# A change to a kernel

A Trainium2 kernel in raw Bass. Each change is traced through the code before it is run; then its result is given, and at the end why.

## The inputs

The reference program's inputs, by name, type and shape:

~~~text
x: float32 [64, 128, 128]
ctx_512: float32 [64, 120, 64]
L0_xattn_Wq: float32 [128, 128]
L0_xattn_Wkv: float32 [256, 64]
L0_xattn_Wo: float32 [128, 128]
L0_ffn_Wr: float32 [8, 128]
L0_ffn_br: float32 [8]
L0_ffn_W1: float32 [8, 512, 128]
L0_ffn_b1: float32 [8, 512]
L0_ffn_W2: float32 [8, 128, 512]
L0_ffn_b2: float32 [8, 128]
L1_xattn_ln1_g: float32 [128]
L1_xattn_ln1_b: float32 [128]
L1_xattn_ln2_g: float32 [128]
L1_xattn_ln2_b: float32 [128]
L1_xattn_a1_wq: float32 [16, 128, 32]
L1_xattn_a1_wk: float32 [16, 128, 32]
L1_xattn_a1_wv: float32 [16, 128, 32]
L1_xattn_a1_li1_w: float32 [512, 128]
L1_xattn_a1_li1_b: float32 [128]
L1_xattn_a1_lnx_g: float32 [128]
L1_xattn_a1_lnx_b: float32 [128]
L1_xattn_a1_lny_g: float32 [128]
L1_xattn_a1_lny_b: float32 [128]
L1_xattn_a1_ln3_g: float32 [128]
L1_xattn_a1_ln3_b: float32 [128]
L1_xattn_a1_li2_w: float32 [128, 512]
L1_xattn_a1_li2_b: float32 [512]
L1_xattn_a1_li3_w: float32 [512, 128]
L1_xattn_a1_li3_b: float32 [128]
L1_xattn_a2_wq: float32 [16, 128, 32]
L1_xattn_a2_wk: float32 [16, 64, 32]
L1_xattn_a2_wv: float32 [16, 64, 32]
L1_xattn_a2_li1_w: float32 [512, 128]
L1_xattn_a2_li1_b: float32 [128]
L1_xattn_a2_lnx_g: float32 [128]
L1_xattn_a2_lnx_b: float32 [128]
L1_xattn_a2_lny_g: float32 [64]
L1_xattn_a2_lny_b: float32 [64]
L1_xattn_a2_ln3_g: float32 [128]
L1_xattn_a2_ln3_b: float32 [128]
L1_xattn_a2_li2_w: float32 [128, 512]
L1_xattn_a2_li2_b: float32 [512]
L1_xattn_a2_li3_w: float32 [512, 128]
L1_xattn_a2_li3_b: float32 [128]
L1_ffn_router_w: float32 [128, 64]
L1_ffn_w1: float32 [64, 128, 128]
L1_ffn_w2: float32 [64, 64, 128]
~~~

## The kernel

This version passes the check below. Parts that the changes do not touch are left out, as marked.

~~~python
import concourse.bass as bass
from concourse import mybir
from contextlib import ExitStack
F32 = mybir.dt.float32
BF16 = mybir.dt.bfloat16
I32 = mybir.dt.int32
U32 = mybir.dt.uint32
ALU = mybir.AluOpType
ACT = mybir.ActivationFunctionType
AX = mybir.AxisListType
P = 128
TOK = 128
# ... lines 13 to 20 left out
E1, TOPK, CAP, I1 = 64, 4, 128, 64
# ... lines 22 to 31 left out
        return Unit(self.base, self.i, self.per, self.r + d)
def build_program(nc, t, out, NB=64):
    NTOK = NB * TOK
    TILES0 = NB + E0
    PAD0 = NTOK
    REGION0 = NTOK + P
    SLOTS0 = E0 * REGION0 + TILES0 * P
    SLOTS1 = E1 * CAP
    CROWS = TOPK * NTOK
    xs_d = nc.dram_tensor("xs_d", (SLOTS0, P), F32).ap()
    y0_d = nc.dram_tensor("y0_d", (NTOK, P), F32).ap()
    list0_d = nc.dram_tensor("list0_d", (SLOTS0, 1), I32).ap()
    xs1_d = nc.dram_tensor("xs1_d", (SLOTS1, P + 2), F32).ap()
    c_d = nc.dram_tensor("c_d", (CROWS, P), F32).ap()
    y127_d = nc.dram_tensor("y127_d", (E1, P), F32).ap()
    ctx = ExitStack()
    with ctx:
        def sb(name, shape, dt=F32):
            return ctx.enter_context(nc.sbuf_tensor(name, shape, dt))
        def sem(name):
            return ctx.enter_context(nc.semaphore(name))
        xres = sb("xres", [P, NB, P])
        ctx_all = sb("ctx_all", [CTX, NB + 1, LAT])
        ctx_sb = ctx_all[:, 1:NB + 1, :]
        pover = sb("pover", [P, NB, E1])
        big = sb("big", [P, 12288])
        W1X = 512 + 4 + P
        w1x0 = big[:, 0:E0 * W1X].rearrange("p (e f) -> p e f", e=E0)
        w2T0 = big[:, E0 * W1X:E0 * W1X + 4096].rearrange("p (e c d) -> p e c d", e=E0, c=4)
        w1S = big[:, 9248:9248 + 4 * W1X].rearrange("p (a f) -> p a f", a=4)
        w1_1 = big[:, 0:8192].rearrange("p (e f) -> p e f", e=E1)
        w2_1 = big[:, 8192:12288].rearrange("p (e h) -> p e h", e=E1 // 2)
        cst = sb("cst", [P, CST_WIDTH - 512])
        cst_i = sb("cst_i", [P, CSTI_WIDTH], I32)
        ident = cst[:, 0:128]
        ones32 = cst[:, 128:160]
        iota64 = cst[:, 160:224]
        slot0 = cst[:, 224:232]
        kmask = cst[:, 232:236]
        neghalf = cst[:, 236:237]
        tilenum = cst[0:1, 238:238 + TILES0]
        dimcol = cst[:, 318:446].rearrange("p (g m) -> p g m", g=NG)
        kone = cst[:, 446:450]
        qmask = cst[:, 450:452]
        padlist0 = cst_i[:, 0:128]
        padlist1 = cst_i[:, 128:256]
        tokid = cst_i[:, 256:264]
# ... lines 79 to 85 stand in the diff
        wkvT0 = big[0:LAT, 10496:10496 + 2 * P]
        woT0 = big[:, 10752:10752 + 2 * P]
        wrT0 = sb("wrT0", [P, E0])
        br0 = sb("br0", [P, E0])
        rw1 = sb("rw1", [P, E1])
        wq, wk, wv, li1, li2, li3 = ([sb(f"{n}{a}", [P, 512]) for a in (1, 2)]
                                     for n in ("wq", "wk", "wv", "li1", "li2", "li3"))
        b2c = [sb(f"b2c{a}", [P, 4]) for a in (1, 2)]
        li1b, li3b, g_ln, b_ln = ([sb(f"{n}{a}", [P, P]) for a in (1, 2)]
                                  for n in ("li1b", "li3b", "g_ln", "b_ln"))
        cols = sb("cols", [P, 2, 6])
        qT = sb("qT", [P, 2, 512])
        kbd = sb("kbd", [P, NG, 512])
        v_all = sb("vS", [P, VSLOT + 4 * VGROUP])
        vS = v_all[:, 0:1024].rearrange("p (a w) -> p a w", a=2)
        prob = sb("prob", [P, 2, 512])
        pT = sb("pT", [P, 2, 512])
        pTm = sb("pTm", [P, 2, 512])
        rd = sb("rd", [P, HEADS])
        rdx = sb("rdx", [P, 2 * P])
        rS = sb("rS", [P, 512])
        oT = sb("oT", [P, 2, 512])
        zS = sb("zS", [P, P])
        zT = sb("zT", [P, P])
        cstat = sb("cstat", [CTX, NB, 2])
        crs = sb("crs", [CTX, NB])
        yT = sb("yT", [P, P])
        cT = yT[0:LAT, 0:CTX]
        c2T = yT[:, 0:CTX]
        denT = sb("denT", [P, 512])
        yb = sb("yb", [P, 2, P])
        tmp = sb("tmp", [P, P])
        xx = sb("xx", [P, P])
        shared = sb("shared", [P, 1024])
        xxb = shared[:, 0:512].rearrange("p (u d) -> p u d", d=P)
        hT = shared[:, 512:1024]
        xo = sb("xo", [P, P])
        ss = sb("ss", [P, 2, P])
        ssa = sb("ssa", [P, P])
        ssb = zeros
        xp = sb("xp", [P, 2, P])
        z3 = sb("z3", [P, P])
        z3T = sb("z3T", [P, P])
        xnS = sb("xnS", [P, 2, P])
        xnT = sb("xnT", [P, P])
        st_h, st_x, st_c, st_3, st_n = (sb(n, [P, 10]) for n in
                                        ("st_h", "st_x", "st_c", "st_3", "st_n"))
# ... lines 133 to 180 left out
        xnR = big[:, 11008:11008 + 8 * P].rearrange("p (u d) -> p u d", d=P)
# ... lines 182 to 197 left out
        cb = [big[:, 512 * k:512 * k + 512] for k in range(RC)]
        csum2 = prob
        acc, acc2, outS = (big[:, 512 * RC + P * RC * k:512 * RC + P * RC * (k + 1)]
                           .rearrange("p (b d) -> p b d", d=P) for k in range(3))
        core = ctx.enter_context(nc.psum_tensor("core", [P, 4, 512], F32))
# ... lines 203 to 213 left out
        s_made = sem("s_made")
        s_init = sem("s_init")
        s_c0 = sem("s_c0")
# ... lines 217 to 264 left out
        s_wS = sem("s_wS")
# ... lines 266 to 274 left out
        s_w1 = sem("s_w1")
        s_xpay = sem("s_xpay")
        s_init1 = sem("s_init1")
# ... lines 278 to 288 left out
        class Work:
            def __init__(self, i, per, off, first, a, base):
# ... lines 291 to 293 left out
                self.batch = i * 2 + first
# ... lines 295 to 340 left out
        def _(sp):
# ... lines 342 to 353 left out
            sp.dma_start(br0[:, :], t["br0"].partition_broadcast(P)).then_inc(s_load0, 16)
            def load_rest():
                sp.dma_start(xres[:, FIRST:NB, :], x_v[:, FIRST:NB, :]).then_inc(s_x[1], 16)
                sp.dma_start(ctx_sb[:, FIRST:NB, :], c_v[:, FIRST:NB, :]).then_inc(s_x[1], 16)
            def load_matrices(a):
                for n, dst in (("wq", wq), ("wk", wk), ("wv", wv), ("li1", li1), ("li2", li2),
                               ("li3", li3), ("b2c", b2c)):
                    rows = LAT if (a == 1 and n in ("wk", "wv")) else P
                    sp.dma_start(dst[a][0:rows, :], t[f"{n}{a}"]).then_inc(s_load, 16)
                    if rows == LAT:
                        sp.dma_start(dst[a][LAT:P, :], t[f"{n}{a}"]).then_inc(s_load, 16)
            def load_vectors(a):
                for n, dst in (("li1b", li1b), ("li3b", li3b), ("g_ln", g_ln), ("b_ln", b_ln)):
                    sp.dma_start(dst[a][:, :], t[f"{n}{a}"].partition_broadcast(P)).then_inc(s_load, 16)
                for k, n in enumerate(("lnxg", "lnxb", "lnyg", "lnyb", "ln3g", "ln3b")):
                    rows = LAT if (a == 1 and n.startswith("lny")) else P
                    sp.dma_start(cols[0:rows, a, k:k + 1], t[f"{n}{a}"]).then_inc(s_load, 16)
                    if rows == LAT:
                        sp.dma_start(cols[LAT:P, a, k:k + 1], t[f"{n}{a}"]).then_inc(s_load, 16)
            def start_lists():
                sp.wait_ge(s_const, 80)
                sp.wait_ge(s_made, 5)
                rows = SLOTS0 // P
                list0_rows = list0_d.rearrange("(r q) o -> r (q o)", q=P)
                for at in range(0, rows, P):
                    n = min(P, rows - at)
                    sp.dma_start(list0_rows[at:at + n, :], padlist0[0:n, :]).then_inc(s_init, 16)
            xs1_v = xs1_d.rearrange("(p e) c -> p e c", e=E1)
            xs1_4 = xs1_d.rearrange("(p a e) c -> p a (e c)", a=E1 // 4, e=4)
            def start_rows1(k):
                sp.dma_start(xs1_4[:, 2 * k:2 * k + 2, :], rows1_4.unsqueeze(1).to_broadcast([P, 2, 4 * (P + 2)]))\
                    .then_inc(s_init1, 16)
            def load_experts0(k):
                if k < 8:
                    e = slice(k, k + 1)
                    sp.dma_start(w1x0[:, e, 0:512], t["w1T0"][:, e, :]).then_inc(s_ffnw, 16)
                    sp.dma_start(w2T0[:, e, :, :], t["w2T0"][:, e, :, :]).then_inc(s_ffnw, 16)
                else:
                    sp.dma_start(w1x0[:, :, 512:516], t["b10"]).then_inc(s_ffnw, 16)
                    sp.dma_start(w1x0[:, :, 516:W1X], t["b20"].partition_broadcast(P)).then_inc(s_ffnw, 16)
            c_rows = c_d.rearrange("(n p a) d -> n p (a d)", p=P, a=4)
            n_c = CROWS // (4 * P)
            def half_a(at):
                u = at(0)
                if u and u.batch == 0:
                    load_rest()
                    start_lists()
# ... lines 401 to 406 stand in the diff
                    load_vectors((u.batch - 12) // 4)
                if u and 18 <= u.batch < 34 and u.batch % 2 == 0:
                    start_rows1((u.batch - 18) // 2)
                if u and 36 <= u.batch <= 52 and u.batch % 2 == 0:
                    load_experts0((u.batch - 36) // 2)
            pipeline_a(sp, half_a)
            sp.wait_ge(s_filled, 1)
            for e in range(E0):
                at = sp.value_load(filled_i[0:1, e:e + 1], min_val=0, max_val=E0 * REGION0)
                n = 9 if e == E0 - 1 else 1
                sp.dma_start(xs_d[bass.ds(at, n * P), :].rearrange("(p a) d -> p a d", a=n),
                             zeros[:, :].unsqueeze(1).to_broadcast([P, n, P])).then_inc(s_pad, 16)
            for s in range(8):
                sp.wait_ge(s_sc[s], SC)
            sp.wait_ge(s_map, 1)
            sp.wait_ge(s_pad, 16 * E0)
            def tile_ids(i, k, more):
                j = i * RING + k
                at = sp.value_load(base_i[0:1, bass.ds(j, 1)], min_val=0, max_val=SLOTS0 - P)
                if positive(n := i * 32):
                    sp.wait_ge(s_ids[k], n)
                    sp.nop(nofuse=True)
                sp.dma_start(ids[:, j:j + 1], list0_d[bass.ds(at, P), :]).then_inc(s_ids[k], 16)
                if positive(n := j + 1 - RING):
                    sp.wait_ge(s_gt, n)
                    sp.nop(nofuse=True)
                sp.dma_start(xg[:, k, :], xs_d[bass.ds(at, P), :]).then_inc(s_ids[k], 16)
            ring_rounds(sp, TILES0, tile_ids, lambda last: None)
# ... lines 435 to 441 stand in the diff
                    if positive(n := y.b(1, -1)):
                        sp.wait_ge(s_x2, n)
# ... lines 444 to 461 stand in the diff
            def load_rows1(j):
                if positive(n := j // RING - 1):
                    sp.wait_ge(s_ysc[j % RING], SC + 16 * (TILES0 // RING + n))
                    sp.nop(nofuse=True)
                sp.dma_start(xg1[j % LOADS], xs1_v[:, j, :]).then_inc(s_rows[j % LOADS], 16)
            for j in range(LOADS):
                load_rows1(j)
            def store_last(i, k, more):
                sp.wait_ge(s_yl, i * RING + k + 1)
                sp.nop(nofuse=True)
                sp.dma_start(y127_d[bass.ds(i * RING + k, 1), :], ylast[127:128, k, :])\
                    .then_inc(s_yld[k], 16)
                if i * RING + k + LOADS < E1:
                    load_rows1(i * RING + k + LOADS)
            ring_rounds(sp, E1, store_last, lambda last: None)
            for k in range(RING):
                sp.wait_ge(s_yld[k], 16 * (E1 // RING))
            for q in range(2):
                sp.dma_start(y127[E1 * q:E1 * q + E1, :], y127_d).then_inc(s_y127d, 16)
            for k in range(RING):
                sp.wait_ge(s_ysc[k], SC + 16 * ((TILES0 + E1) // RING))
            c_v4 = c_d.rearrange("(t k) d -> t k d", k=TOPK)
            def load_c(i, k):
                if positive(n := (i * RC + k) - RC + 1):
                    sp.wait_ge(s_cs, n)
                    sp.nop(nofuse=True)
                sp.dma_start(cb[k].rearrange("p (k d) -> p k d", k=TOPK),
                             c_v4[bass.ds((i * RC + k) * P, P), :, :]).then_inc(s_cld[k], 16)
            def store_out(i, k):
                sp.wait_ge(s_fin, i * RC + k + 1)
                sp.nop(nofuse=True)
                sp.dma_start(out[bass.ds((i * RC + k) * P, P), :], outS[:, k, :])\
                    .then_inc(s_out[k], 16)
            for k in range(RC):
                load_c(0, k)
            for i in range(NB // RC - 1):
                for k in range(RC):
                    store_out(i, k)
                    load_c(i + 1, k)
            for k in range(RC):
                store_out(NB // RC - 1, k)
            for k in range(RC):
                sp.wait_ge(s_out[k], OUT + 16 * (NB // RC))
            sp.wait_ge(s_c0, 16 * n_c)
        @block.tensor
        def _(pe):
            mm, tr = nc.tensor.matmul, nc.tensor.transpose
# ... lines 509 to 518 left out
            pe.wait_ge(s_made, 6)
            pe.wait_ge(s_x[0], 32)
            def score_rows_a(u):
# ... lines 522 to 524 left out
                for k in range(2):
# ... lines 526 to 528 left out
                    for q in range(2):
                        for g in (2 * k, 2 * k + 1):
                            r = slice(32 * g, 32 * g + 32)
# ... lines 532 to 534 left out
            def score_columns_a(u):
                s = u.slot
                pe.wait_ge(s_anmT, u.n(1, 1))
                for j in range(4):
                    q = j // 2
                    for g in range(NG):
                        r = slice(32 * g, 32 * g + 32)
# ... lines 542 to 555 left out
            def half_a(at):
# ... lines 557 to 559 left out
                if h:
                    pe.wait_ge(s_z, h.n(1, 1))
                    tr(m0[:, 0:P], zS[:, :], ident)
                    tr(m0[0:LAT, P:P + CTX], ctx_sb[:, h.batch, :], ident[0:CTX, 0:CTX]).then_inc(s_ht, 1)
# ... lines 564 to 567 left out
                if t3:
                    pe.wait_ge(s_xn, t3.n(1, 1))
                    tr(m0[:, 256:384], xnR[:, t3.batch % 8, :], ident).then_inc(s_xnt, 1)
# ... lines 571 to 656 left out
            def score_rows(u):
# ... lines 658 to 662 left out
                for c in range(4):
                    for g in range(NG):
                        r = slice(32 * g, 32 * g + 32)
# ... lines 666 to 687 left out
            def score_columns(u):
                s, T = u.slot, u.T
                for c in range(4):
                    for g in range(NG):
                        r = slice(32 * g, 32 * g + 32)
# ... lines 693 to 696 left out
                for c in range(4):
                    for g in range(NG):
                        r = slice(32 * g, 32 * g + 32)
# ... lines 700 to 702 left out
            def context_products(h):
                for c in range(2):
                    for q, b in enumerate((obank, dbank)):
                        r = slice(LAT * q, LAT * q + LAT)
# ... lines 707 to 710 left out
                for q, b in enumerate((obank, dbank)):
                    r = slice(LAT * q, LAT * q + LAT)
# ... lines 713 to 715 left out
            def half_b(at):
# ... lines 717 to 733 left out
                if h:
# ... lines 735 to 738 left out
                    if h.a:
                        tr(m0[:, P:P + CTX], ctx_all[:, h.batch:h.batch + 2, :].rearrange("p b c -> p (b c)"),
                           ident[0:CTX, 0:CTX])
                        last = tr(m0[0:LAT, P:P + CTX], ctx_sb[:, h.batch, :], ident[0:CTX, 0:CTX])
# ... lines 743 to 750 left out
                    router_logits(t4, m1[:, 128:192], rw1, E1)
                if t6 and t6.a:
                    router_counts(t6, m1[:, 256:384], E1)
                if h:
                    pe.wait_ge(s_zT, h.n(1, 1))
                    if t:
                        pe.wait_ge(s_denT, t.l(1, 1))
                    if h.a:
                        project(h, dbank, wq[1], zT[:, :], TOK, s_qps)
                    else:
                        project(h, dbank, wk[0], yT[:, :], TOK, s_kps)
                if u:
                    pe.wait_ge(s_nm, u.l(1, 1))
                    mm(m0[:, 0:P], nm_up, identb[:, :], start=True, stop=True).then_inc(s_nmt, 1)
                if t2:
                    pe.wait_ge(s_z3, t2.l(1, 1))
                    tr(m0[:, 384:512], z3[:, :], ident).then_inc(s_z3t, 1)
                if u:
                    score_columns(u)
                if h:
                    if t:
                        pe.wait_ge(s_oTb, t.l(1, 1))
                    if h.a:
                        pe.wait_ge(s_q, h.n(1, 1))
                        context_products(h)
                    else:
                        project(h, obank, wq[0], zT[:, :], TOK, s_qps)
                if t4 and t4.a:
                    pe.wait_ge(s_lg, t4.gb(1, 1))
                if t6 and t6.a:
                    pe.wait_ge(s_cumr, t6.gb(1, 1))
                if t2:
                    if t3:
                        pe.wait_ge(s_sum, t3.l(1, 1))
                    pe.wait_ge(s_z3T, t2.l(1, 1))
                    for c in range(4):
                        last = mm(m1[:, c * P:(c + 1) * P], li2[t2.a][:, c * P:(c + 1) * P],
                                  z3T[:, :], start=True, stop=True)
                    last.then_inc(s_li2, 1)
                if t:
                    pe.wait_ge(s_oTb, t.l(1, 1))
                    if u:
                        pe.wait_ge(s_nmT, u.l(1, 1))
                    for g in range(4):
                        last = mm(m0[:, 0:P], oT[:, t.slot, g * P:(g + 1) * P],
                                  li1[t.a][:, g * P:(g + 1) * P], start=(g == 0), stop=(g == 3))
                    last.then_inc(s_li1, 1)
                if h and not h.a:
# ... lines 799 to 805 stand in the diff
                pe.nop(nofuse=True)
                tr(bank[4 + q][:, 0:P], glu[:, q, :], ident).then_inc(s_htr, 1)
            def over_t(u, j):
                pe.wait_ge(s_gT, u.count(1, -1))
                if positive(j):
                    pe.wait_ge(s_poT, j)
                tr(bank[1][:, P:2 * P], pover[:, 2 * j:2 * j + 2, :].rearrange("p b e -> p (b e)"), ident)\
                    .then_inc(s_pot, 1)
            def out1(u, q, i, k):
                pe.wait_ge(s_hT, u.count(1, 1))
                pe.wait_ge(s_y, u.count(1, -1))
                if positive(n := Unit(0, u.i, RING, u.r).count(1, -1)):
                    pe.wait_ge(s_yl, n)
                mm(bank[6 + q][:, 0:P], h0T[:, q, 0:P],
                   w2_1[:, bass.ds(i * (RING // 2) + k // 2, 1), :].rearrange("p o h -> p (o h)"),
                   start=True, stop=True).then_inc(s_yps, 1)
            def tile1(i, k, more):
                u = Unit(TILES0, i, RING, k)
                q = k % 2
                pe.wait_ge(s_gT, u.count(1, 1))
                pe.wait_ge(s_h, u.count(1, -1))
                mm(bank[2 + q][:, 0:P], xgT[:, q, :],
                   w1_1[:, bass.ds(i * RING + k, 1), :].rearrange("p o f -> p (o f)"),
                   start=True, stop=True).then_inc(s_hps, 1)
                if q == 1:
                    over_t(u.shift(2), i * (RING // 2) + k // 2)
                if i * RING + k + 2 < E1:
                    tokens_in(u.shift(2), q)
                if earlier(i, k, 1):
                    glu_t(u.shift(-1), 1 - q)
                if earlier(i, k, 2):
                    out1(u.shift(-2), q, i, k - 2)
            def end1(last):
                u = Unit(TILES0, last, RING, RING - 1)
                glu_t(u, 1)
                out1(u.shift(-1), 0, last, RING - 2)
                out1(u, 1, last, RING - 1)
            for k in range(2):
                tokens_in(Unit(TILES0, 0, RING, k), k)
            ring_rounds(pe, E1, tile1, end1)
            pe.wait_ge(s_y127d, 32)
            def step_c(i, k):
                u = Unit(0, i, RC, k)
                q, b = k % 2, i * RC + k
                if positive(n := u.count(1, -1)):
                    pe.wait_ge(s_acc, n)
                rows = slice(E1 * q, E1 * q + E1)
# ... lines 853 to 857 left out
        def _(act):
# ... lines 859 to 863 left out
                    act.wait_ge(s_ht, h.n(1, 1))
                    af(cT[:, :], m0[0:LAT, P:P + CTX], ACT.Copy)
                    af(zT[:, :], m0[:, 0:P], ACT.Copy).then_inc(s_zT, 1)
                if t3:
                    act.wait_ge(s_xnt, t3.n(1, 1))
                    af(xnT[:, :], m0[:, 256:384], ACT.Copy).then_inc(s_xnT, 1)
                if h:
                    act.wait_ge(s_qps, h.n(1, 1))
                    for q in range(2):
                        last = af(qT[:, h.slot, q * P:(q + 1) * P], m1[:, 0:P], ACT.Identity,
                                  bias=zeros[:, 0:1], scale=qmask[:, q:q + 1])
                    last.then_inc(s_q, 1)
                    for j in range(4):
                        last = af(kT2[:, h.slot, j * CTX:(j + 1) * CTX], m1[:, P:P + CTX], ACT.Identity,
                                  bias=kone[:, j:j + 1], scale=kmask[:, j:j + 1])
                    last.then_inc(s_k, 1)
                if u:
                    act.wait_ge(s_acols, u.n(1, 1))
                    for k in range(2):
                        dst = pTmb[k][0:CTX, :, :] if u.slot else pTb[0:CTX, 2 * k:2 * k + 2, :]
                        af(dst, core[0:CTX, 2 * k:2 * k + 2, :], ACT.Exp).then_inc(s_aexp, 1)
                if h:
                    if t:
                        act.wait_ge(s_aval, t.n(1, 1))
                    at_v = VSLOT * h.slot
                    af(v_all[0:CTX, at_v:at_v + 4 * VGROUP].rearrange("p (g w) -> p g w", g=NG)[:, :, 0:P]
                       .rearrange("p g (j c) -> p g j c", j=4)[:, :, :, 0:D0],
                       m1[0:CTX, 256:384].rearrange("p (g j d) -> p g j d", g=NG, j=4), ACT.Copy)\
                        .then_inc(s_v, 1)
            pipeline_a(act, half_a)
            def hidden0(u, q):
                act.wait_ge(s_hps, u.count(1, 1))
                if positive(n := u.count(1, -3)):
                    act.wait_ge(s_yps, n)
                for c in range(1, 4):
                    last = af(hidT[u.r % 4][:, c * P:(c + 1) * P], bank[2 + q][:, c * P:(c + 1) * P],
                              ACT.Relu, bias=w1S[:, u.r % 4, 512 + c:513 + c])
                last.then_inc(s_hT, 1)
            def weights0(j):
                e = act.value_load(etile_i[0:1, bass.ds(j, 1)], min_val=0, max_val=E0 - 1)
                if positive(j - 3):
                    act.wait_ge(s_y, j - 3)
                af(w1S[:, j % 4, :], w1x0[:, bass.ds(e, 1), :].rearrange("p o f -> p (o f)"), ACT.Copy)\
                    .then_inc(s_wS, 1)
            def tile0(i, k, more):
                hidden0(Unit(0, i, RING, k), k % 2)
                if i * RING + k + 2 < TILES0:
                    weights0(i * RING + k + 2)
            act.wait_ge(s_map, 1)
            act.wait_ge(s_ffnw, 288)
            weights0(0)
            weights0(1)
            ring_rounds(act, TILES0, tile0, lambda last: None)
            def inputs_b(h):
                act.wait_ge(s_ht, h.n(1, 1))
                if positive(n := h.l(1, 0)):
                    act.wait_ge(s_vps, n)
                if h.a:
                    af(c2T[:, :], m0[:, P:P + CTX], ACT.Identity,
                       bias=cols[:, 1, 3:4], scale=cols[:, 1, 2:3])
                else:
                    af(yT[:, :], m0[:, 0:P], ACT.Identity, bias=cols[:, 0, 3:4], scale=cols[:, 0, 2:3])
                af(zT[:, :], m0[:, 0:P], ACT.Identity, bias=cols[:, h.a, 1:2], scale=cols[:, h.a, 0:1])\
                    .then_inc(s_zT, 1)
            def half_b(at):
                u, t2, t4, t5, h = at(0), at(-2), at(-4), at(-5), at(1)
                if t4 and t4.a:
                    act.wait_ge(s_xnt, t4.gb(1, 1))
                    if h:
                        act.wait_ge(s_ht, h.n(1, 1))
                    af(xnT[:, :], m0[:, 256:384], ACT.Copy).then_inc(s_xnT, 1)
                if h:
                    inputs_b(h)
                if u:
                    af(e_warm[:, :], neghalf[:, :], ACT.Exp)
                    act.wait_ge(s_nmt, u.l(1, 1))
                    if t2:
                        act.wait_ge(s_z3t, t2.l(1, 1))
                    af(nm3T[:, :], m0[:, 0:P], ACT.Copy).then_inc(s_nmT, 1)
                if h and h.a:
                    act.wait_ge(s_qps, h.n(1, 1))
                    af(qT[:, h.slot, :], dbank[:, :], ACT.Copy).then_inc(s_q, 1)
                if h and not h.a:
                    act.wait_ge(s_kps, h.l(1, 1))
                    af(kT2[:, h.slot, :], dbank[:, :], ACT.Copy).then_inc(s_k, 1)
                if t2:
                    act.wait_ge(s_z3t, t2.l(1, 1))
                    af(z3T[:, :], m0[:, 384:512], ACT.Identity, bias=cols[:, t2.a, 5:6], scale=cols[:, t2.a, 4:5])\
                        .then_inc(s_z3T, 1)
                if u:
                    act.wait_ge(s_scoreT, u.l(1, 1))
                    if positive(n := u.l(1, 0)):
                        act.wait_ge(s_val, n)
                    for k in range(2):
                        af(pTb[0:u.T, 2 * k:2 * k + 2, :], core[0:u.T, 2 * k:2 * k + 2, :], ACT.Exp,
                           scale=SCALE).then_inc(s_pexp, 1)
                if h and h.a:
                    act.wait_ge(s_kps, h.l(1, 1))
                    act.wait_ge(s_vps, h.l(1, 1))
                    af(kT2[:, h.slot, 0:4 * CTX].rearrange("p (q w) -> p q w", q=2), pair[:, :, 0:2 * CTX],
# ... lines 964 to 1020 left out
        def _(pool):
            g_ = nc.gpsimd
            def rstd(st, added, n, rows=P, a=1.0, c=EPS):
                g_.tensor_scalar(st[0:rows, 8:9], st[0:rows, 7:8], a, c, ALU.mult, ALU.add).then_inc(added, 1)
                pool.wait_ge(added, n)
                pool.nop(nofuse=True)
                return g_.tensor_tensor(st[0:rows, 9:10], st[0:rows, 8:9], neghalf[0:rows, :], ALU.pow)
            def normalise(dst, src, st, rows=P):
                return g_.tensor_scalar(dst, src, st[0:rows, 6:7], st[0:rows, 9:10],
                                        ALU.subtract, ALU.mult)
            pool.wait_ge(s_const, 80)
            def half_a(at):
# ... lines 1033 to 1037 left out
                if t2:
                    pool.wait_ge(s_nvar, t2.n(1, 1))
                    pool.nop(nofuse=True)
                    rstd(st_n, s_nadd, t2.n(1, 1)).then_inc(s_nrstd, 1)
                    pool.wait_ge(s_nrstd, t2.n(1, 1))
                    pool.nop(nofuse=True)
                    if positive(n := t2.batch // 8 * 32):
                        pool.wait_ge(s_sc[t2.batch % 8], n)
                        pool.nop(nofuse=True)
                    if positive(n := t2.n(1, -1)):
                        pool.wait_ge(s_xnt, n)
                        pool.nop(nofuse=True)
                    normalise(xnR[:, t2.batch % 8, :], xres[:, t2.batch, :], st_n).then_inc(s_xn, 1)
                if t5:
                    if t5.off == 0 and isinstance(t5.i, int):
                        pool.wait_ge(s_init, 16 * NINIT)
                    pool.wait_ge(s_dest, t5.n(1, 1))
                    pool.nop(nofuse=True)
                    s = t5.batch % 8
                    g_.indirect_dma_start(out=list0_d, out_offset=bass.IndirectOffsetOnAxis(
                        ap=dest0[:, s:s + 1], axis=0), in_=tokid[:, s:s + 1],
                        in_offset=None).then_inc(s_sc[s], 16)
                    g_.indirect_dma_start(out=xs_d, out_offset=bass.IndirectOffsetOnAxis(
                        ap=dest0[:, s:s + 1], axis=0), in_=xnR[:, s, :],
                        in_offset=None).then_inc(s_sc[s], 16)
            pipeline_a(pool, half_a)
            def scatter(u, k, dst, at, src):
                pool.wait_ge(s_y, u.count(1, 1))
                pool.nop(nofuse=True)
                g_.indirect_dma_start(out=dst, out_offset=bass.IndirectOffsetOnAxis(
                    ap=at.bitcast(U32), axis=0), in_=src[:, k, :], in_offset=None,
                    bounds_check=dst.shape[0] - 1, oob_is_err=False)\
                    .then_inc(s_ysc[k], 16)
            def context_roots(g):
                b = slice(8 * g, 8 * g + 8)
                pool.wait_ge(s_cvar, g + 1)
                pool.nop(nofuse=True)
                g_.tensor_scalar(crs[:, b], cstat[:, b, 1], 1.0, EPS, ALU.mult, ALU.add).then_inc(s_cadd, 1)
                pool.wait_ge(s_cadd, g + 1)
                pool.nop(nofuse=True)
                g_.tensor_tensor(crs[:, b], crs[:, b], neghalf[0:CTX, :].to_broadcast([CTX, 8]), ALU.pow)\
                    .then_inc(s_crstd, 1)
            def ids_there(j):
                pool.wait_ge(s_ids[j % RING], j // RING * 32 + 32)
            tile_rows = lambda j: ids[:, j:j + 1]
            for j in range(TILES0):
                if j < NB and j % 8 == 6:
# ... lines 1085 to 1091 stand in the diff
                pool.nop(nofuse=True)
                if k == 0 and positive(n := u.l(1, 0)):
                    pool.wait_ge(s_val, n)
                    pool.nop(nofuse=True)
                g_.affine_select(out=pTmb[k][:, :, :].rearrange("p g (c s) -> p (g c) s", c=4),
                                 in_=pTb[:, 2 * k:2 * k + 2, :].rearrange("p g (c s) -> p (g c) s", c=4),
                                 compare_op=ALU.is_gt, fill=0.0, base=0, pattern=[[0, 8], [-1, P]],
                                 channel_multiplier=1).then_inc(s_pmask, 1)
            def scatter_pick(v, k):
                if v and v.a:
                    pool.wait_ge(s_xpay, v.b(1, 1))
                    pool.wait_ge(s_dest, v.gb(1, 1))
                    pool.nop(nofuse=True)
                    g_.indirect_dma_start(out=xs1_d, out_offset=bass.IndirectOffsetOnAxis(
                        ap=dest[:, v.bs, k:k + 1], axis=0), in_=xpay[:, v.bs, k, :],
                        in_offset=None, bounds_check=SLOTS1 - 1, oob_is_err=False)\
                        .then_inc(s_sc1[v.bs], 16)
            def half_b(at):
                u, t, t2, t3, t6, t7, t8, h2 = (at(0), at(-1), at(-2), at(-3), at(-6), at(-7),
                                                at(-8), at(2))
                if t2:
                    g_.tensor_tensor(ssa[:, :], xxb[:, t2.ring, :], xo[:, :], ALU.add).then_inc(s_ssa, 1)
                    pool.wait_ge(s_ssa, t2.l(1, 1))
                    pool.nop(nofuse=True)
                    if t2.a:
                        g_.tensor_tensor(ssb[:, :], ssa[:, :], xres[:, t2.batch, :], ALU.add).then_inc(s_ssb, 1)
                        pool.wait_ge(s_ssb, t2.b(1, 1))
                        pool.nop(nofuse=True)
                    if positive(n := t2.l(1, -1)):
                        pool.wait_ge(s_sum, n)
                        pool.nop(nofuse=True)
                    g_.tensor_tensor(ss[:, t2.slot, :], (ssb if t2.a else ssa)[:, :], li3b[t2.a][:, :], ALU.add)\
                        .then_inc(s_ss, 1)
                scatter_pick(t7, 1)
                scatter_pick(t8, 3)
                if h2:
                    pool.wait_ge(s_hvar, h2.n(1, 1))
                    pool.nop(nofuse=True)
                    if h2.a:
                        rstd(st_h, s_hadd, h2.n(1, 1)).then_inc(s_hrstd, 1)
                    else:
                        rstd(st_h, s_hadd, h2.n(1, 1), a=1.0 + EPS, c=EPS * EPS).then_inc(s_hrstd, 1)
                if t3 and t3.a:
                    pool.wait_ge(s_nvar, t3.gb(1, 1))
                    pool.nop(nofuse=True)
                    rstd(st_n, s_nadd, t3.gb(1, 1)).then_inc(s_nrstd, 1)
                scatter_pick(t8, 2)
                if u and u.a == 0:
                    mask_pair(u, 0)
                    mask_pair(u, 1)
                if h2:
                    pool.wait_ge(s_xvar, h2.l(1, 1))
                    pool.nop(nofuse=True)
                    rstd(st_x, s_xadd, h2.l(1, 1)).then_inc(s_xrstd, 1)
                    pool.wait_ge(s_xrstd, h2.l(1, 1))
                    if positive(n := h2.n(1, 0)):
                        pool.wait_ge(s_ht, n)
                        pool.nop(nofuse=True)
                    normalise(zS[:, :], xx[:, :], st_x).then_inc(s_z, 1)
                    if positive(n := h2.l(1, -3)):
                        pool.wait_ge(s_xo, n)
                        pool.nop(nofuse=True)
                    g_.tensor_tensor(xxb[:, h2.ring, :], xx[:, :], li1b[h2.a][:, :], ALU.add)\
                        .then_inc(s_xxb, 1)
                scatter_pick(t6, 0)
                if t:
                    pool.wait_ge(s_3var, t.l(1, 1))
# ... lines 1159 to 1165 stand in the diff
                u = Unit(0, i, RC, k)
                pool.wait_ge(s_cld[k], CLD + u.i * 16 + 16)
                pool.nop(nofuse=True)
                if positive(n := u.count(1, -1)):
                    pool.wait_ge(s_fin, n)
                    pool.nop(nofuse=True)
                g_.tensor_tensor(csum2[:, k % 2, 0:256], cb[k][:, 0:256], cb[k][:, 256:512],
                                 ALU.add).then_inc(s_cs, 1)
            for j in range(NB):
                step_c(j // RC, j % RC)
        @block.vector
        def _(dve):
            v_ = nc.vector
            def after():
                dve.drain()
            def copy(o, i):
                return v_.tensor_copy(o, i)
            def norm_stats(st, src, done, rows=P):
                v_.bn_stats(st[0:rows, 0:6], src)
                after()
                v_.bn_aggr(st[0:rows, 6:8], st[0:rows, 0:6]).then_inc(done, 1)
            def normalise(dst, src, st, rows=P):
                return v_.tensor_scalar(dst, src, st[0:rows, 6:7], st[0:rows, 9:10],
                                        ALU.subtract, ALU.mult)
            v_.memset(zeros[:, :], 0.0).then_inc(s_made, 1)
            v_.memset(onesb[:, :], 1.0)
            v_.memset(count1[:, :], 0.0)
            v_.memset(nma, 0.0)
            v_.memset(ctx_all[:, 0, :], 0.0)
            v_.memset(v_all[:, :], 0.0).then_inc(s_made, 1)
            dve.wait_ge(s_made, 2)
            for s in range(2):
                v_.memset(v_all[:, VSLOT * s:VSLOT * s + 4 * VGROUP].rearrange("p (g w) -> p g w", g=NG)[:, :, 0:P]
                          .rearrange("p g (j c) -> p g j c", j=4)[:, :, :, D0:D0 + 1], 1.0)
            dve.wait_ge(s_const, 80)
            copy(count0[:, :], slot0)
# ... lines 1202 to 1207 stand in the diff
            for s in range(2):
                copy(pay_i[:, s, :, 0], cst_i[:, 264 + 4 * s:268 + 4 * s])
            dve.wait_ge(s_load0, 16 * 6)
            v_.tensor_scalar(wqT0[:, :], wqT0[:, :], float(D0) ** -0.5, None, ALU.mult)\
                .then_inc(s_made, 1)
            dve.wait_ge(s_x[0], 32)
            def top_a(v):
                dve.wait_ge(s_lg, v.n(1, 1))
                dve.nop(nofuse=True)
                v_.max(out=v8[:, :], in_=lg[:, 0:E0]).then_inc(s_apick, 1)
            def index_a(v):
                dve.wait_ge(s_apick, v.n(2, 1))
                dve.nop(nofuse=True)
                v_.max_index(i8[:, :], v8[:, :], lg[:, 0:E0]).then_inc(s_apick, 1)
            def mask_a(v):
                dve.wait_ge(s_apick, v.n(2, 2))
                v_.tensor_tensor(mask_b[:, 0:E0], iota64[:, 0:E0], i8[:, 0:1].to_broadcast([P, E0]),
                                 ALU.is_equal).then_inc(s_mask, 1)
            def positions_a(v):
                v_.tensor_tensor(pos[:, 0:E0], dbank[:, P:P + E0], count0[:, :], ALU.add).then_inc(s_apos, 1)
            def counts_a(v):
                dve.wait_ge(s_apos, v.n(2, 1))
                v_.tensor_tensor(count0[:, :], dbank[:, P + E0:P + 2 * E0], count0[:, :], ALU.add)\
                    .then_inc(s_cumr, 1)
            def weighted_a(v):
                v_.tensor_tensor(posw[:, 0:E0], pos[:, 0:E0], mask_b[:, 0:E0], ALU.mult).then_inc(s_apos, 1)
            def tokens_a(v):
                s = v.batch % 8
                if positive(n := v.batch // 8 * 32):
                    dve.wait_ge(s_sc[s], n)
                v_.tensor_scalar(tokid[:, s:s + 1], tokid[:, s:s + 1], 8.0 * P, None, ALU.add)
            def dest_a(v):
                dve.wait_ge(s_apos, v.n(2, 2))
                v_.tensor_reduce(dest0[:, v.batch % 8:v.batch % 8 + 1], posw[:, 0:E0], AX.X, ALU.max).then_inc(s_dest, 1)
            def maxima_a(u):
                for k in range(2):
                    dve.wait_ge(s_ascore, u.n(2, k + 1))
                    dve.nop(nofuse=True)
                    last = v_.tensor_reduce(nma[:, 16:P + 16].rearrange("p (g k) -> p g k", g=NG)[:, 2 * k:2 * k + 2, 0:4],
                                            core[:, 2 * k:2 * k + 2, 0:4 * CTX]
                                            .rearrange("p g (j t) -> p g j t", j=4),
                                            AX.X, ALU.max, negate=True)
                last.then_inc(s_anm, 1)
            def add_maxima_a(u):
                dve.wait_ge(s_anmt, u.n(1, 1))
                dve.wait_ge(s_q, u.n(1, 1))
                v_.tensor_tensor(qT[:, u.slot, 0:2 * P], qT[:, u.slot, 0:2 * P], obank[:, 0:2 * P], ALU.add)\
# ... lines 1255 to 1270 left out
            def half_a(at):
# ... lines 1272 to 1274 left out
                if h2:
                    v_.bn_stats(st_h[:, 0:6], xres[:, h2.batch, :]).then_inc(s_hst, 1)
# ... lines 1277 to 1281 left out
                if t2:
                    dve.wait_ge(s_li1, t2.n(1, 1))
                    v_.tensor_tensor(xres[:, t2.batch, :], xres[:, t2.batch, :], m0[:, 0:P], ALU.add)\
# ... lines 1285 to 1292 left out
                if t2:
# ... lines 1294 to 1296 left out
                    v_.bn_stats(st_n[:, 0:6], xres[:, t2.batch, :]).then_inc(s_nst, 1)
# ... lines 1298 to 1308 left out
                if h2:
# ... lines 1310 to 1312 left out
                    normalise(zS[:, :], xres[:, h2.batch, :], st_h).then_inc(s_z, 1)
# ... lines 1314 to 1412 left out
            def first_rows(h):
                s, b = h.bs, h.batch
                dve.wait_ge(s_y0[s], h.pair(16) + 16)
                v_.tensor_tensor(xres[:, b, :], xres[:, b, :], yb[:, s, :], ALU.add).then_inc(s_x2, 1)
            def first_stats(h):
                if h.a == 0:
                    dve.wait_ge(s_x2, h.b(1, 1))
                    v_.bn_stats(st_h[:, 0:6], xres[:, h.batch, :]).then_inc(s_ln, 1)
# ... lines 1421 to 1425 left out
            def centre(h):
                src = xp[:, h.bs, :] if h.a else xres[:, h.batch, :]
# ... lines 1428 to 1503 left out
            def overflow_weights(v):
                v_.scalar_tensor_tensor(pover[:, v.batch, :], expl[:, :], rsum[:, :], over[:, :],
# ... lines 1506 to 1517 left out
            def half_b(at):
# ... lines 1519 to 1542 left out
                if t3:
                    dve.wait_ge(s_ss, t3.l(1, 1))
                    dve.wait_ge(s_li3, t3.l(1, 1))
                    dst = xres[:, t3.batch, :] if t3.a else xp[:, t3.bs, :]
# ... lines 1547 to 1557 left out
                if t3 and t3.a:
                    dve.wait_ge(s_sum, t3.l(1, 1))
                    v_.bn_stats(st_n[:, 0:6], xres[:, t3.batch, :]).then_inc(s_n6, 1)
# ... lines 1561 to 1591 left out
                if t3 and t3.a:
# ... lines 1593 to 1595 left out
                    v_.scalar_tensor_tensor(xnS[:, t3.bs, :], xres[:, t3.batch, :], st_n[:, 6:7],
# ... lines 1597 to 1690 left out
def layouts(np, a):
# ... lines 1692 to 1725 left out
    o["w2_1"] = c(a["L1_ffn_w2"].reshape(E1 // 2, 2 * I1, P).transpose(1, 0, 2))
# ... lines 1727 to 1741 left out
~~~

## The check

Each version is built for the chip and then run in the instruction-level simulator with its race detector on. The run must end, and the outputs must be finite and agree with the reference within bounds. A version can fail by a data race, a semaphore race, a deadlock, NaN or inf, wrong values, a read of memory that it has not written, or a refusal by the build. The simulator fills memory that was never written with NaN and refuses most reads of bytes that still belong to an earlier tile.

## Change 1, to the kernel above

~~~diff
--- before.py
+++ after.py
@@ -79,7 +79,7 @@
         ltri = sb("ltri", [P, P], BF16)
         onesb = sb("onesb", [P, P], BF16)
         zeros = sb("zeros", [P, P])
-        zeros4 = big[:, 0:512]
+        zeros4 = big[:, 9248:9248 + 512]
         rows1_4 = big[:, 9760:9760 + 4 * (P + 2)]
         rows1_i = rows1_4.bitcast(I32).rearrange("p (e c) -> p e c", c=P + 2)
         wqT0 = big[:, 10368:10368 + P]
@@ -401,6 +401,8 @@
                 if u and u.batch >= 2:
                     sp.wait_ge(s_zT, u.n(1, 0))
                     sp.nop(nofuse=True)
+                if u:
+                    sp.dma_start(c_rows[u.batch], zeros4).then_inc(s_c0, 16)
                 if u and u.batch in (10, 14):
                     load_matrices((u.batch - 10) // 4)
                 if u and u.batch in (12, 16):
@@ -435,7 +437,6 @@
             for k in range(RING):
                 sp.wait_ge(s_ysc[k], SC + 16 * (TILES0 // RING))
             sp.wait_ge(s_y, TILES0)
-            sp.wait_ge(s_made, 7)
             def half_b(at):
                 y, t3 = at(4), at(-3)
                 if y and y.a == 0:
@@ -444,18 +445,11 @@
                         sp.nop(nofuse=True)
                     sp.dma_start(yb[:, y.bs, :], y0_d[bass.ds(y.batch * P, P), :])\
                         .then_inc(s_y0[y.bs], 16)
-                if t3 and t3.a and t3.batch < n_c // 2:
-                    for k in range(2):
-                        sp.dma_start(c_rows[2 * t3.batch + k], zeros4).then_inc(s_c0, 16)
-                if t3 and t3.a and t3.batch == n_c // 2 + 2:
-                    sp.wait_ge(s_c0, 16 * n_c)
-                    sp.nop(nofuse=True)
-                if t3 and t3.a and n_c // 2 + 2 <= t3.batch < n_c // 2 + 10:
-                    k = t3.batch - n_c // 2 - 2
-                    e = slice(8 * k, 8 * k + 8)
+                if t3 and t3.a and t3.batch in (4, 6):
+                    e = slice(0, E1 // 2) if t3.batch == 4 else slice(E1 // 2, E1)
                     sp.dma_start(w1_1[:, e, :], t["w1_1"][:, e, :]).then_inc(s_w1, 16)
-                    e = slice(4 * k, 4 * k + 4)
-                    sp.dma_start(w2_1[:, e, :], t["w2_1"][:, e, :]).then_inc(s_w1, 16)
+                if t3 and t3.a and t3.batch == 8:
+                    sp.dma_start(w2_1, t["w2_1"]).then_inc(s_w1, 16)
             pipeline_b(sp, half_b)
             for s in range(2):
                 sp.wait_ge(s_sc1[s], 64 * (NB // 2))
@@ -799,7 +793,7 @@
                     pe.wait_ge(s_k, h.n(1, 1))
                     mm(dbank[:, :], yT[:, :], wv[0][:, :], start=True, stop=True).then_inc(s_vps, 1)
             pipeline_b(pe, half_b)
-            pe.wait_ge(s_w1, 16 * 16)
+            pe.wait_ge(s_w1, 48)
             def glu_t(u, q):
                 pe.wait_ge(s_h, u.count(1, 1))
                 pe.wait_ge(s_hT, u.count(1, -1))
@@ -1085,7 +1079,7 @@
                     context_roots(j // 8)
                 ids_there(j)
                 scatter(Unit(0, 0, RING, j), j % RING, y0_d, tile_rows(j), yS)
-            g_.memset(zeros4, 0.0).then_inc(s_made, 1)
+            pool.wait_ge(s_c0, 16 * (CROWS // (4 * P)))
             pool.wait_ge(s_init1, 16 * 8)
             def mask_pair(u, k):
                 pool.wait_ge(s_pexp, u.l(2, k + 1))
@@ -1159,7 +1153,6 @@
                     pool.nop(nofuse=True)
                     rstd(st_3, s_3add, t.l(1, 1)).then_inc(s_3rstd, 1)
             pipeline_b(pool, half_b)
-            pool.wait_ge(s_c0, 16 * (CROWS // (4 * P)))
             for j in range(E1):
                 scatter(Unit(TILES0, 0, RING, j), j % RING, c_d, xg1_i[j % LOADS][:, P:P + 1], yS1)
             def step_c(i, k):
@@ -1202,6 +1195,7 @@
             copy(pickb[:, :, :], rS[:, :].rearrange("p (c t) -> p c t", c=4))
             copy(identb[:, :], ident)
             copy(ltri[:, :], xx[:, :]).then_inc(s_made, 1)
+            v_.memset(zeros4, 0.0)
             v_.memset(rows1_4, 0.0).then_inc(s_made, 1)
             dve.wait_ge(s_made, 4)
             copy(rows1_i[:, :, P:P + 2], padlist1.rearrange("p (e c) -> p e c", c=2)[:, 0:4, :]).then_inc(s_made, 1)
~~~

### Trace

1. The hunks, in order.
- `zeros4` moves from `big[:, 0:512]` to `big[:, 9248:9760]`.
- SP `half_a` gains one DMA per unit, `c_rows[u.batch]` from `zeros4`, incrementing `s_c0`.
- SP loses `wait_ge(s_made, 7)`.
- SP `half_b` loses the zero stores, the `s_c0` wait and the eight-part loads. It gains `w1_1` halves at `t3.batch` 4 and 6, and all of `w2_1` at 8, on `s_w1`.
- PE waits `s_w1` for 48 instead of 256.
- Pool loses the memset of `zeros4` with the seventh `s_made`. It waits for `s_c0` before `half_b` instead of after it.
- DVE gains `v_.memset(zeros4, 0.0)` in front of the `rows1_4` memset.

2. Map of `big`, per partition in fp32 columns. W1X = 512+4+128 = 644. The columns `slot0` (224:232) point to E0 = 8, and `load_experts0` runs k = 0..7 for experts. `w1x0` is 0..5152 and `w2T0` 5152..9248. `w1S` is 9248..11824, with slots 9248..9892, 9892..10536, 10536..11180 and 11180..11824. `rows1_4` is 9760..10280, `wqT0` 10368..10496, `wkvT0` 10496..10752, `woT0` 10752..11008 and `xnR` 11008..12032. The new `zeros4`, 9248..9760, touches none of the attention weights, `rows1_4` or `xnR`. It lies wholly inside slot 0 of `w1S`.

3. Is `zeros4` written before its first read? DVE memsets it, then `v_.memset(rows1_4, 0.0).then_inc(s_made, 1)`. The increments are: zeros 1, `v_all` 2, `ltri` 3, `rows1_4` 4, `rows1_i` 5, `wqT0` 6. At batch 0 SP runs `start_lists()`, whose `sp.wait_ge(s_made, 5)` stands before the new DMA in the same half. The ScalarE/VectorE queues are strict FIFO in the Trainium skill's PSUM page, and the fifth increment comes from a later DVE instruction that itself follows `dve.wait_ge(s_made, 4)`. The first read is closed. The threshold 6 at PE is unchanged, and the only printed wait for 7 is removed with its increment.

4. Counts. With NB = 64, NTOK = 8192, CROWS = 32768 and n_c = 32768/512 = 64. Units 0, 31 and 63 write `c_rows[0]`, `[31]` and `[63]`, so every row is zeroed once and `s_c0` ends at 1024. Pool waits for 16*64 = 1024, and SP's last `16 * n_c` is the same. Each source is [128, 512] and each destination row block is 128 by 4*128, so the shapes agree. `s_w1` receives three increments of 16, giving 48. No deadlock comes from these: SP issues all 64 before it waits for anything that Pool makes after the new wait.

5. Does the row zeroing end before the scatters into `c_d`? Pool waits `s_c0` at 1024 before `pipeline_b` and scatters after it, on the same engine. Full increments mean landed data, so this is closed.

6. Phase B loads. `w1_1[:, 0:32]` covers 0..4096 and the other half 4096..8192. Before `half_b` SP waits `sp.wait_ge(s_y, TILES0)`, so all level-0 tiles have used `w1x0` and `w2T0`. `w2_1` writes 8192..12288 at `t3.batch == 8`, over `zeros4` and `rows1_4`. Could a zero store still be reading there? Pool has waited for both `s_c0` and `s_init1` before its first `half_b`. SP's steps wait `s_x2` from DVE, and DVE's halves wait `s_ss` from Pool; by batch 8 with a = 1 those chains have passed through Pool many times. That overwrite is ordered.

7. The other writer over `zeros4` is ACT. `weights0(0)` does `af(w1S[:, j % 4, :], w1x0[...], ACT.Copy)` with j = 0, writing 9248..9892, all 512 columns of `zeros4` included. What precedes it? The printed lines run without a gap from `pipeline_a(act, half_a)` to `act.wait_ge(s_map, 1)`, `act.wait_ge(s_ffnw, 288)`, `weights0(0)`. Inside `weights0`, `positive(j - 3)` is false for j = 0. There is no wait on `s_c0`.

8. Does `s_ffnw` at 288 cover the reads? 288 is 18 DMAs: 16 expert loads at batches 36..50, and two more at batch 52. The zero stores of batches 53..63 are issued on SP after the last of these, so even an assumed FIFO queue would not cover those eleven. The Trainium skill's DMA page says that completion is not FIFO per issuing engine, so the earlier ones are not strictly covered either.

9. Does `s_map` cover them? Its increment is in omitted DVE lines. In the version before, `s_c0` was incremented only in SP's `half_b`, which comes after SP's own `sp.wait_ge(s_map, 1)`. A wait on `s_c0` ahead of `s_map` would have hung the passing kernel, and the diff adds none. Batch 63's store is issued after `sp.wait_ge(s_zT, 63)`. The visible signals after it from SP are the `s_pad` DMAs, which follow `s_filled`; SP waits for `s_map` and then for `s_pad` itself. No printed line carries completion of the zero stores to DVE or ACT.

10. Is the overlap just theoretical in time? Several pipeline stages follow batch 63's issue before the map can be built, so the DMA has probably read its data in a usual run, and the zeros would be right. Yet the accesses are a DMA read of SBUF and an ACT write of the same bytes with no semaphore between them. The first wait on `s_c0` is Pool's, after all TILES0 scatters, which is long after `weights0(0)`. A late store would copy weights into `c_d`.

11. The older neighbour `rows1_4` is also under slots 0 and 1. Its DMAs come at batches 18..32, ahead of the expert loads on the same SP queue. That differs from the new reads, which continue to batch 63, past the last `s_ffnw` DMA.

12. Weighing. Initialisation, counts, the `c_d` scatters and the phase B loads are ordered. The fault is the late DMA reads of `zeros4` against ACT's write to `w1S` slot 0. It holds on every schedule as a missing order, while wrong values would need an unusually late DMA. The forecast is a data race reported at the first `weights0` copy; the remaining doubt is the detector's treatment of a DMA that finished earlier in time and the omitted makers of `s_map`.

Verdict before the run: it fails with a data race (chance of passing: 21 in 100).

### Result

The version failed with a data race.

~~~text
RaceCondition: Single-core race (core 0)
WRITE(big) without proper synchronization with prior op READ(big) that updates s_c0 to 1024, but this WRITE only waited on s_c0 >= 848. The prior op is SDMA packets on HWDGE queue of SP (qSPDynamicHW) engines 0,1,2,3,4,5,6,7,8,9,10,11,12,13,14,15 (#146 on engine 0).
Prior Instruction I-325 :  SP DMACopy out=[dt.float32@c_d_set+4128768:[[512, 128], [1, 512]]] in=[dt.float32@big_set+9248:[[12288, 128], [1, 512]]] queue=qSPDynamicHW mode=Copy oob_is_err=True cce_op=AluOpType.bypass single_packet=False ant_dge_precooked=True  update:S[s_c0]+=16
Current Instruction I-30641 : ACT Activation out=[dt.float32@big_set+9248:[[12288, 128], [1, 644]]] in=[dt.float32@big_set:R[Activation_tmp_30639][[12288, 128], [1, 644]], 0, 1, 0] func=ActivationFunctionType.Copy  update:S[s_wS]++1
~~~

## Trying a fix

Step 7 found it: I-325 reads `big_set+9248` for batch 63 (4128768 = 63 * 65536), raising `s_c0` to 1024; I-30641 is ACT's `weights0` copy. Its 848 equals 53 stores, batches 0 to 52. ACT needs the full count before slot 0 is overwritten.

~~~diff
--- before.py
+++ after.py
@@ -906,4 +906,5 @@
             act.wait_ge(s_map, 1)
             act.wait_ge(s_ffnw, 288)
+            act.wait_ge(s_c0, 16 * (CROWS // (4 * P)))
             weights0(0)
             weights0(1)
~~~

ACT now waits for 16 * 64 = 1024, so all 64 reads of `zeros4` end before `weights0(0)` writes slot 0. SP issues every store inside `half_a`, before any wait that needs level 0 output, so no deadlock should follow. The remaining risk is a second fault behind this one: the phase B weight loads now start at `t3.batch` 4, and left-out lines may still use parts of `big`. Chance of passing: 84 in 100.

The patched version passed the check.

The run confirms that ACT's wait for 1024 cures the race and hangs nothing in the simulator; the patched version was not run on a chip. No order beyond the hazard is asked for, though ACT can no longer begin its first weight copy while late zero stores are in flight. The worry about other uses of `big` rested on left-out lines, and no fault came of it. The phase B hunks were not tested alone.

## Why change 1 failed

The rule that decides the case: a buffer that a DMA on SP's queue reads may be overwritten by another engine only after a wait, direct or through another engine, on that DMA's completion or on that of a later DMA whose writes are ordered behind its reads. The Trainium skill's DMA page gives the full count as the sign of completion. Within one ring a later packet's write comes after an earlier packet's read, so loads queued later can cover earlier stores' reads, but not reads queued after the last load.

Before the change `zeros4` stood at columns 0 to 512, was memset by Pool after the level-0 scatter loop, and was stored only in phase B, so `w1S` never overlapped it.

A chip could store weights where zeros belong in `c_d`, though only if a store ran very late (not run).

The trace in hindsight. Step 7 and the first half of step 8 decided it: slot 0 is written with no wait on `s_c0`, and eleven stores come after the last `s_ffnw` load. The second half of step 8 is too strict for these reads. Completion is indeed not FIFO per issuing engine, but the later loads spread over the same 16 engines, and in each ring their writes come after the earlier stores' reads.

Step 9 rested partly on left-out DVE lines for `s_map`; the result shows that it carries nothing past 848. Step 12's doubt about the detector did not save the version: the detector reported the missing order, though the message does not give the time at which the store finished. Step 10's likely timing remains a guess. Step 11's distinction holds: the `rows1_4` reads are queued before the expert loads, so the same ring order covers them, and the patched version passed without a wait on `s_init1` in ACT.

To carry over. When a DMA source buffer is moved under another buffer's columns and its stores are spread over a loop, find each later writer of those columns and check that it waits for the stores' own full count, or for something ordered after every one of their reads; look first at the stores issued after the last load that the writer already waits for.
